# A change to a kernel

A Trainium2 kernel in raw Bass. Each change is traced through the code before it is run; then its result is given, and at the end why.

## The inputs

From the reference program:

~~~python
kernel_name = 'mk_seq_postln_d2_jaxref_r4_0bd434'
~~~

The reference program's inputs, by name, type and shape:

~~~text
L0_attn_x: float32 [2, 2048, 256]
L0_attn_W_in: float32 [1024, 256]
L0_attn_W_conv: float32 [512, 1, 4]
L0_attn_W_xproj: float32 [48, 512]
L0_attn_W_dt: float32 [512, 16]
L0_attn_b_dt: float32 [512]
L0_attn_A_log: float32 [512, 16]
L0_attn_D: float32 [512]
L0_attn_W_out: float32 [256, 512]
L0_ffn_W_in: float32 [2040, 256]
L0_ffn_b_in: float32 [2040]
L0_ffn_W_out: float32 [256, 2040]
L1_attn_Wq: float32 [256, 1024]
L1_attn_Wk: float32 [256, 256]
L1_attn_Wv: float32 [256, 256]
L1_attn_Wo: float32 [1024, 256]
L1_ffn_gate_w: float32 [64, 256]
L1_ffn_w_gate: float32 [64, 192, 256]
L1_ffn_w_up: float32 [64, 192, 256]
L1_ffn_w_down: float32 [64, 256, 192]
~~~

## The kernel

This version passes the check below. Parts that the changes do not touch are left out, as marked.

~~~python
# ... lines 1 to 4 stand in the diff
ACT = mybir.ActivationFunctionType
F32 = mybir.dt.float32
F32R = mybir.dt.float32r
P = 128
BATCH, LENGTH, DM = 2, 2048, 256
TOKENS = BATCH * LENGTH
KD = DM // P
class Tally:
    def __init__(self, sem, per=1, ahead=0):
        self.sem, self.per, self.ahead = sem, per, ahead
    def credit(self, eng):
        eng.sem_inc(self.sem, self.ahead * self.per)
    def at(self, rnd, k=None):
        return (rnd + self.ahead) * self.per + (self.per if k is None else k)
def mamba(nc, x_T, W_inT, conv_w, W_xprojT, W_dtT, b_dt, A_log, D_skip, sel_bc, ident, y_scr):
    DI, NST, RANK, TAPS = 512, 16, 16, 4
    DB = DI // P
    TC = 512
    CHUNKS = TOKENS // TC
    PER_SEQ = LENGTH // TC
    NBC = RANK + 2 * NST
    LOW = 64
# ... lines 27 to 39 stand in the diff
            return ctx.enter_context(nc.sbuf_tensor(name, shape, dt))
        def pb(name, shape):
            return ctx.enter_context(nc.psum_tensor(name, shape, F32))
        def tally(name, per=1, ahead=0):
            sems.append(nc.alloc_semaphore(name))
            return Tally(sems[-1], per, ahead)
        w_in = sb("w_in", [P, KD, 2 * DI])
        w_xp = sb("w_xp", [P, DB, PARTS])
        w_dt = sb("w_dt", [RANK, DI])
        taps = sb("taps", [P, DB, TAPS])
        dt_bias = sb("dt_bias", [P, DB])
        a_log = sb("a_log", [P, DB, NST])
        neg_a = sb("neg_a", [P, DB, NST])
        d_skip = sb("d_skip", [P, DB])
        sel = sb("sel", [PARTS, 2 * NST, P], F32R)
        idn = sb("idn1", [P, P])
        skip = sb("skip", [P, DB, P])
        xt = sb("xt", [P, 2, KD, TC])
# ... lines 58 to 79 stand in the diff
        xt_ld = [tally("xt_ld0", 16), tally("xt_ld1", 16)]
        sel_ready = tally("sel_ready")
# ... lines 82 to 111 stand in the diff
            def load(sem, *pairs):
                for dst, src in pairs:
                    with nc.allow_non_contiguous_dma(reason="small vectors, once"):
                        sp_eng.dma_start(dst, src).then_inc(sem, 16)
            load(front_ld.sem,
                 (w_in[:, :, :], W_inT.rearrange("(k p) n -> p k n", p=P)),
                 (taps[:, :, :], conv_w.rearrange("(d p) t -> p d t", p=P)))
            load(xt_ld[0].sem, (xt[:, 0, :, :], xT_view[:, :, 0:TC]))
            load(consts.sem,
# ... lines 121 to 123 left out
                 (w_dt[:, :], W_dtT),
                 (dt_bias[:, :], b_dt.rearrange("(d p) -> p d", p=P)),
                 (d_skip[:, :], D_skip.rearrange("(d p) -> p d", p=P)),
                 (idn[:, :], ident),
                 (sel_in[:, 0:NST, :], sel_bc[:, 0:NST, :]),
                 (sel_in[:, NST:, :], sel_bc[:, NST:, :]))
# ... lines 130 to 380 stand in the diff
                if t > 1:
                    pool.wait_ge(conv_step.sem, conv_step.at(k - 1, j * (TAPS - 1) + t - 1))
                nc.gpsimd.tensor_tensor(xc[:, k % 2, j, :], xc[:, k % 2, j, :], tapped[:, j % 2, t - 1, :],
                                        ALU.add).then_inc(conv_step.sem, 1)
            def halo(k):
                pool.wait_ge(tap_done.sem, tap_done.at(k))
                pool.sem_inc(pool_seen.sem)
                if (k + 1) % PER_SEQ:
                    ins = nc.gpsimd.tensor_copy(xraw[:, :, 0:TAPS - 1], xraw[:, :, TC:])
                else:
                    ins = nc.gpsimd.memset(xraw[:, :, 0:TAPS - 1], 0.0)
                ins.then_inc(halo_done.sem, 1)
            pool.wait_ge(consts.sem, 16 * CONSTS)
# ... lines 394 to 427 stand in the diff
                            ins = nc.vector.scalar_tensor_tensor(xc[:, 0, j, :], xraw[:, j, t:t + TC], taps[:, j, t:t + 1],
                                                                 xc[:, 0, j, :], ALU.mult, ALU.add)
                        ins.then_inc(tap_done.sem, 1)
            def low_parts(k):
# ... lines 432 to 491 stand in the diff
NT = TOKENS // P
def tree_ffn(nc, y_scr, x_rows, W_outT, F_inT, F_bias, F_outT, ident, x2_rows, x2_T):
    DI, PAR, DEPTH = 512, 8, 7
    NODES = 2 ** (DEPTH + 1) - 1
    WIDTH = PAR * NODES
    DB = DI // P
    LB = 4
    LC = WIDTH // LB
    NB = -(-WIDTH // P)
    TAIL = WIDTH - (NB - 1) * P
# ... lines 502 to 506 left out
    with ExitStack() as ctx:
        def sb(name, shape, dt=F32):
            return ctx.enter_context(nc.sbuf_tensor(name, shape, dt))
        def pb(name, shape):
            return ctx.enter_context(nc.psum_tensor(name, shape, F32))
        def tally(name, per=1, ahead=0):
            sems.append(nc.alloc_semaphore(name))
            return Tally(sems[-1], per, ahead)
# ... lines 515 to 518 left out
        idn = sb("idn2", [P, P])
# ... lines 520 to 536 left out
        ps_l = pb("ps_l", [P, LB, 512])
        ps_o = pb("ps_o", [P, 512])
        ps_d = pb("ps_d", [P, 512])
        ps_t = pb("ps_t", [P, 2, 4, P])
# ... lines 541 to 574 left out
        def _(sp):
# ... lines 576 to 578 left out
            load(0, slice(0, P))
            for dst, src, ready in (
                (w_out[:, :, :], W_outT.rearrange("(d p) n -> p d n", p=P), front_ld),
                (idn[:, :], ident, front_ld),
                (f_in[:, :, :], F_inT.rearrange("(k p) n -> p k n", p=P), consts),
                (f_bias[:, :], F_bias.rearrange("(o n) -> o n", o=1).to_broadcast((P, WIDTH)), consts),
            ):
                sp.dma_start(dst, src).then_inc(ready.sem, 16)
            load(1, slice(P, 2 * P))
# ... lines 588 to 595 left out
            load(0, slice(2 * P, 3 * P))
            with sp.Fori(0, NT // 2) as i:
                ahead = [sp.snap(((2 * i + s + 3) % NT) * P) for s in range(2)]
                here = [sp.snap((2 * i + s) * P) for s in range(2)]
                prev = [sp.snap(((2 * i + s + NT - 1) % NT) * P) for s in range(2)]
                for s in range(2):
# ... lines 602 to 605 left out
                    sp.dma_start(x2T_view[:, :, bass.ds(prev[s], P)], x2T[:, 1 - s, :, :]).then_inc(x2T_out[1 - s].sem, 16)
# ... lines 607 to 618 left out
        def _(pe):
# ... lines 620 to 625 left out
            def turn(t, use, blocks):
                pe.wait_ge(tr_ev.sem, tr_ev.at(t, use - 1))
                for b, (rows, src) in enumerate(blocks):
                    last = nc.tensor.transpose(ps_t[0:rows, use % 2, b, :], src, idn[:, :])
# ... lines 630 to 641 left out
            def nodes_out(t, s):
                pe.wait_ge(masked.sem, masked.at(t))
                flat = acts[:, s, :, :].rearrange("p a n -> p (a n)")
                for g in range(TG + 1):
                    if g < TG:
                        blocks = [(min(P, WIDTH - b * P), flat[:, b * P:min((b + 1) * P, WIDTH)]) for b in range(4 * g, 4 * g + 4)]
                        turn(t, 1 + g, blocks)
# ... lines 649 to 666 left out
            for k in range(KD):
                last = nc.tensor.transpose(ps_t[:, 1, k, :], x1[:, 0, k * P:(k + 1) * P], idn[:, :])
# ... lines 669 to 684 left out
        def _(act):
            def take(t, use, dst, src):
                act.wait_ge(tr_ps.sem, tr_ps.at(t, use + 1))
                return nc.scalar.activation(dst, src, ACT.Copy)
            def take_x(step, use, dst):
                take(step, use, dst, ps_t[:, use % 2, 0:KD, :]).then_inc(tr_ev.sem, 1)
            def gate(t, s, first=False):
# ... lines 692 to 694 left out
                nc.scalar.activation(acts[:, s, :, :], lg[:, s, :, :], ACT.Silu).then_inc(silu_done.sem, 1)
            def take_nodes(t, s):
                act.wait_ge(fo_ps.sem, fo_ps.at(t - 1))
                for g in range(TG):
                    whole = 4 if g < TG - 1 else 3
                    ins = take(t, 1 + g, mT[:, 4 * g:4 * g + whole, :], ps_t[:, (1 + g) % 2, 0:whole, :])
                    if whole < 4:
                        ins = nc.scalar.activation(mT[0:TAIL, NB - 1, :], ps_t[0:TAIL, (1 + g) % 2, 3, :], ACT.Copy)
                    ins.then_inc(tr_ev.sem, 1)
# ... lines 704 to 706 left out
            nc.scalar.activation(x1T[:, 0, :, :], ps_t[:, 1, 0:KD, :], ACT.Copy).then_inc(tr_ev.sem, 1)
# ... lines 708 to 719 left out
        def _(pool):
# ... lines 721 to 736 left out
        def _(dve):
# ... lines 738 to 742 left out
            def norm1(t, s, first=False):
# ... lines 744 to 751 left out
                nc.vector.tensor_scalar(x1[:, s, :], r1[:, s, :], mv[:, 0, 0:1], rstd[:, 0, :], ALU.subtract,
                                        ALU.mult).then_inc(x1_ready.sem, 1)
                dve.wait_ge(x1_ready.sem, x1_ready.at(t))
            def path(t, s):
# ... lines 756 to 760 left out
                for d in range(DEPTH):
# ... lines 762 to 766 left out
                    nc.vector.scalar_tensor_tensor(kids[:, :, :, 1], lg[:, s, :, lo:lo + n], 0.0, here, ALU.is_gt,
                                                   ALU.mult).then_inc(tree.sem, 1)
# ... lines 769 to 772 left out
                nc.vector.tensor_tensor(acts[:, s, :, :], acts[:, s, :, :], reach[:, s, :, :], ALU.mult).then_inc(masked.sem, 1)
# ... lines 774 to 776 left out
            def norm2(t, s, i):
# ... lines 778 to 785 left out
                nc.vector.tensor_scalar(x2[:, s, :], r2[:, :], mv[:, 1, 0:1], rstd[:, 1, :], ALU.subtract,
                                        ALU.mult).then_inc(x2_ready.sem, 1)
# ... lines 788 to 807 left out
HEADS, KV, HD = 16, 4, 64
GROUP = HEADS // KV
def qkv(nc, x2_T, Wqk, Wv, rope_q, rope_k, q_scr, k_scr, v_scr):
    TC = 512
    CHUNKS = TOKENS // TC
# ... lines 813 to 818 left out
    with ExitStack() as ctx:
        def sb(name, shape, dt=F32):
            return ctx.enter_context(nc.sbuf_tensor(name, shape, dt))
        def pb(name, shape):
            return ctx.enter_context(nc.psum_tensor(name, shape, F32))
        def tally(name, per=1, ahead=0):
            sems.append(nc.alloc_semaphore(name))
            return Tally(sems[-1], per, ahead)
# ... lines 827 to 834 left out
        ps_qk = pb("ps_qk", [P, 2, 2, TC])
# ... lines 836 to 838 left out
        xt_ld = [tally("xt3_ld0"), tally("xt3_ld1")]
# ... lines 840 to 849 left out
        def _(sp):
            sp.dma_start(xt[:, 0, :, :], xT_view[:, :, 0:TC]).then_inc(xt_ld[0].sem, 16)
# ... lines 852 to 854 left out
            for half in range(2):
                cols = slice(half * LENGTH // 2, (half + 1) * LENGTH // 2)
                for kind, src in enumerate((rope_q, rope_k)):
                    sp.dma_start(rope[:, kind, :, cols], src[:, :, cols]).then_inc(rope_ld[half].sem, 16)
                if half == 0:
                    sp.dma_start(xt[:, 1, :, :], xT_view[:, :, TC:2 * TC]).then_inc(xt_ld[1].sem, 16)
# ... lines 861 to 887 left out
        def _(pe):
# ... lines 889 to 908 left out
        def _(act):
# ... lines 910 to 917 left out
        def _(dve):
            odd_done.credit(dve)
            dve.wait_ge(rope_ld[0].sem, 32)
            with dve.Fori(0, CHUNKS // 2) as i:
                pos = [dve.snap(((2 * i + s) % (CHUNKS // 2)) * TC) for s in range(2)]
                dve.wait_ge(rope_ld[1].sem, rope_ld[1].at(i % 2 - 1))
                for s in range(2):
                    c = 2 * i + s
                    for p in range(PAIRS):
                        slot = (s * PAIRS + p) % 2
                        kind = p // KV
# ... lines 929 to 941 left out
def attention(nc, q_scr, k_scr, v_scr, ident, causal, attn):
    BAND = 4
    QT = LENGTH // P
    BANDS = QT // BAND
    CW = 512
    CB = CW // P
    UNITS = [(BANDS - 1 - k, k) for k in range(BANDS // 2)]
    NU = len(UNITS)
    CHUNKS = [[(s, j, c) for s in unit for j in range(BAND) for c in range(s + 1)] for unit in UNITS]
    GROUPS = [[(s, kb) for s in unit for kb in range(CB * (s + 1))] for unit in UNITS]
    STEPS = len(CHUNKS[0])
# ... lines 953 to 957 left out
    RING = 5
# ... lines 959 to 971 left out
    def blocks(s, j, c):
        return CB if c < s else j + 1
    def place(k, s, j, kb):
# ... lines 975 to 978 left out
    def use(k, g):
        return k * TURNS + g + (g > FOLD[k])
# ... lines 981 to 986 left out
    with ExitStack() as ctx:
        def sb(name, shape, dt=F32):
            return ctx.enter_context(nc.sbuf_tensor(name, shape, dt))
        def pb(name, shape):
            return ctx.enter_context(nc.psum_tensor(name, shape, F32))
        def tally(name, per=1, ahead=0):
            sems.append(nc.alloc_semaphore(name))
            return Tally(sems[-1], per, ahead)
        idn = sb("idn3", [P, P])
# ... lines 996 to 1053 left out
        def _(sp):
# ... lines 1055 to 1108 left out
        def _(pe):
# ... lines 1110 to 1129 left out
            def weigh(hx, group, k, g):
                s, kb = GROUPS[k][g]
                lo = max(0, kb - BAND * s) * P
                pe.wait_ge(t_out.sem, t_out.at(hx, use(k, g) + 1))
                if kb == 0:
                    pe.wait_ge(o_ev.sem, o_ev.at(hx, 2 * k + (s == UNITS[k][1])))
                if kb % BAND == 0:
                    pe.wait_ge(v_set.sem, v_set.at(group, V_ORDER.index(kb // BAND) + 1))
                for part in range(2):
                    last = nc.tensor.matmul(ps_o[:, lo:], vbuf[:, kb, :, :],
                                            probsT[:, g % SLOTS, part, lo:],
                                            start=kb == 0 and part == 0, stop=kb == BAND * s + BAND - 1 and part == 1)
                last.then_inc(pv_done.sem, 1)
# ... lines 1143 to 1189 left out
        def _(pool):
# ... lines 1191 to 1243 left out
        def _(act):
# ... lines 1245 to 1291 left out
        def _(dve):
# ... lines 1293 to 1370 left out
def route(nc, attn, x2_rows, Wo, gate_wT, ident, before, iota_e, v_first, base, e_base, iota_g, incl, no_place,
# ... lines 1372 to 1374 left out
    STEPS = 9
    sems = []
    with ExitStack() as ctx:
        def sb(name, shape, dt=F32):
            return ctx.enter_context(nc.sbuf_tensor(name, shape, dt))
        def pb(name, shape):
            return ctx.enter_context(nc.psum_tensor(name, shape, F32))
        def tally(name, per=1, ahead=0):
            sems.append(nc.alloc_semaphore(name))
            return Tally(sems[-1], per, ahead)
        w_o = sb("w_o", [P, AB, DM])
        w_g = sb("w_g", [P, KD, EXPERTS])
        idn = sb("idn4", [P, P])
# ... lines 1388 to 1390 left out
        at = sb("at", [P, 2, AD])
# ... lines 1392 to 1720 left out
        def sb(name, shape, dt=F32):
            return ctx.enter_context(nc.sbuf_tensor(name, shape, dt))
        def pb(name, shape):
            return ctx.enter_context(nc.psum_tensor(name, shape, F32))
        def tally(name, per=1, ahead=0):
            sems.append(nc.alloc_semaphore(name))
            return Tally(sems[-1], per, ahead)
        idn = sb("idn5", [P, P])
# ... lines 1729 to 1732 left out
        place = sb("place", [P, 2, 1], I32)
# ... lines 1734 to 1747 left out
        ps_y = pb("ps_y5", [P, 2, 512])
# ... lines 1749 to 1767 left out
        y_out = [tally("y5_out0", 16), tally("y5_out1", 16)]
# ... lines 1769 to 1956 left out
        def sb(name, shape, dt=F32):
            return ctx.enter_context(nc.sbuf_tensor(name, shape, dt))
        def tally(name, per=1, ahead=0):
            sems.append(nc.alloc_semaphore(name))
            return Tally(sems[-1], per, ahead)
# ... lines 1962 to 2069 left out
def constants():
# ... lines 2071 to 2073 left out
    RANK, NST = 16, 16
    n = np.arange(2 * NST)
    sel = np.zeros((64 + RANK + 2 * NST, 2 * NST, P), f)
# ... lines 2077 to 2120 left out
~~~

## The check

Each version is built for the chip and then run in the instruction-level simulator with its race detector on. The run must end, and the outputs must be finite and agree with the reference within bounds. A version can fail by a data race, a semaphore race, a deadlock, NaN or inf, wrong values, a read of memory that it has not written, or a refusal by the build. The simulator fills memory that was never written with NaN and refuses most reads of bytes that still belong to an earlier tile.

## Change 1, to the kernel above

~~~diff
--- before.py
+++ after.py
@@ -1,4 +1,5 @@
 from contextlib import ExitStack
+import itertools
 import concourse.bass as bass
 from concourse import mybir
 from concourse.alu_op_type import AluOpType as ALU
@@ -27,13 +28,26 @@
     PARTS = LOW + NBC
     HALVES = 2
     DH = DB // HALVES
-    XP, DT, Z = DB, DB + 1, 2 * DB + 1
-    USES = 3 * DB + 1
-    ADD_AT = (1, 2, 2, 3, 3, 4, 4, 5, 5, 6, 6, 7)
-    SKIP_AT, SILU_AT, XP_AT, DT_AT, Z_AT, DELTA_AT = 5, 8, 9, 10, 12, 14
-    SOFT_AT = (12, 13, 14)
+    STEPS = HALVES * NST
+    UNITS = CHUNKS * STEPS
+    RING, DRIVES = 3, 3
+    FIRST_USES, USES = 2 * DB + 1 + DH, 3 * DB + 1
+    B_AHEAD = 4
+    X_AT, Z1_AT, XP_AT, LOW_AT, DT_AT, Z0_AT = (1, 3, 5, 7), (9, 11), 18, 20, (21, 23, 25, 27), (29, 31)
+    TAP_AT = tuple(3 * j + 3 + h for j in range(DB) for h in range(2))
+    ADD_AT = tuple(3 * j + a for j in range(DB) for a in (5, 6, 6))
+    SILU_X_AT, SILU_Z1_AT, SILU_Z0_AT = (14, 16), 22, 2
+    SOFT_AT, DELTA_AT = (24, 28), (27, 31)
+    U1_AT, U0_AT = 2, 29
     y_out_view = y_scr.rearrange("(d p) t -> p d t", p=P)
     xT_view = x_T.rearrange("(k p) t -> p k t", p=P)
+    def use_of(kind, k, j=0):
+        if kind == "z1":
+            return FIRST_USES + USES * k + (DB if k + 1 < CHUNKS else 0) + j - DH
+        place = {"x": 0, "xp": DB, "dt": DB + 1, "z0": 2 * DB + 1}[kind] + j
+        if k == 0:
+            return place
+        return FIRST_USES + USES * (k - 1) + place + (DH if kind != "x" else 0)
     sems = []
     with ExitStack() as ctx:
         def sb(name, shape, dt=F32):
@@ -58,22 +72,23 @@
         xraw = sb("xraw", [P, DB, TC + TAPS - 1])
         tapped = sb("tapped", [P, 2, TAPS - 1, TC])
         xc = sb("xc", [P, 2, DB, TC])
-        sz = sb("sz", [P, 2, DB, TC])
+        sz = sb("sz", [P, DB, TC])
         dbc = sb("dbc", [PARTS, 2, TC], F32R)
-        dt_in = sb("dt_in", [RANK, 2, TC])
-        sp = sb("sp", [P, DB, TC])
+        dt_in = sb("dt_in", [RANK, TC])
+        sp = sb("sp", [P, DH, TC])
         delta = sb("delta", [P, 2, DB, TC])
-        u = sb("u", [P, 2, DB, TC])
-        dBx = sb("dBx", [P, 2, DB, TC])
-        h = sb("h", [P, 2, DB, TC])
-        hc = sb("hc", [P, 2, DB, TC])
-        b_sb = sb("b_sb", [P, 2, 1, TC])
-        yg = sb("yg", [P, DB, TC])
+        u = sb("u", [P, DB, TC])
+        dBx = sb("dBx", [P, DRIVES, DH, TC])
+        h = sb("h", [P, 2, DH, TC])
+        hc = sb("hc", [P, 2, DH, TC])
+        b_all = sb("b_all", [P, NST, TC])
+        yg = sb("yg", [P, HALVES, DH, TC])
         h_in = sb("h_in", [P, NST, DB])
-        sel_in = hc[0:PARTS, :, :, :].rearrange("p s d t -> p (s d t)").rearrange("p (n q) -> p n q", q=P)
-        ps_y = pb("ps_y", [P, DB, TC])
-        ps_a = pb("ps_a", [P, 2, TC])
-        ps_bc = pb("ps_bc", [P, 1, TC])
+        sel_in = b_all[0:PARTS, :, :].rearrange("p n t -> p (n t)")[:, 0:2 * NST * P].rearrange("p (n q) -> p n q", q=P)
+        ps_y = pb("ps_y", [P, DH, TC])
+        ps_a = pb("ps_a", [P, RING, TC])
+        ps_b = pb("ps_b", [P, TC])
+        ps_c = pb("ps_c", [P, 1, TC])
         ps_f = pb("ps_f", [P, TC])
         front_ld = tally("front_ld", 32)
         consts = tally("consts")
@@ -82,30 +97,35 @@
         zeroed = tally("zeroed")
         nega_step = tally("nega_step")
         skip_ready = tally("skip_ready", DB)
-        front_ps = tally("front_ps", USES)
-        front_ev = tally("front_ev", USES)
+        front_ps = tally("front_ps")
+        front_ev = tally("front_ev")
         high_done = tally("high_done")
         tap_done = tally("tap_done", DB * TAPS)
         conv_step = tally("conv_step", DB * (TAPS - 1))
         halo_done = tally("halo_done")
-        xc_ready = tally("xc_ready")
-        sz_ready = tally("sz_ready")
+        xc_ready = tally("xc_ready", HALVES)
+        sz_ready = tally("sz_ready", HALVES)
         sp_step = tally("sp_step", 3)
-        delta_ready = tally("delta_ready")
+        delta_ready = tally("delta_ready", HALVES)
         u_ready = tally("u_ready", HALVES)
         b_ready = tally("b_ready", NST)
         b_taken = tally("b_taken", NST)
-        c_ready = tally("c_ready", NST)
-        dA_ready = tally("dA_ready", NST * DB)
-        dbx_done = tally("dbx_done", NST * HALVES)
-        scan_done = tally("scan_done", NST * DB)
-        carry_done = tally("carry_done", NST)
+        c_ready = tally("c_ready")
+        dA_ready = tally("dA_ready", DH)
+        dbx_done = tally("dbx_done")
+        scan_done = tally("scan_done", DH)
+        carry_done = tally("carry_done")
         pool_seen = tally("pool_seen1")
-        hc_done = tally("hc_done", NST)
-        reduce_done = tally("reduce_done", NST)
-        ygated = tally("ygated")
-        y_out = tally("y_out", 16)
+        hc_done = tally("hc_done")
+        reduce_done = tally("reduce_done")
+        ygated = tally("ygated", HALVES)
+        y_out = [tally("y_out0", 16), tally("y_out1", 16)]
         CONSTS = 9
+        def parts_of(q):
+            return q // STEPS, q // NST % HALVES, q % NST
+        def carries(q):
+            return q // STEPS % PER_SEQ < PER_SEQ - 1
+        carry_no = list(itertools.accumulate([int(carries(q)) for q in range(UNITS)]))
         block = ctx.enter_context(nc.Block())
         @block.sync
         def _(sp_eng):
@@ -130,251 +150,253 @@
             load(xt_ld[1].sem, (xt[:, 1, :, :], xT_view[:, :, TC:2 * TC]))
             for c in range(CHUNKS):
                 if c + 2 < CHUNKS:
-                    sp_eng.wait_ge(front_ps.sem, front_ps.at(c))
+                    sp_eng.wait_ge(front_ps.sem, use_of("z1", c, DB - 1) + 1)
                     load(xt_ld[c % 2].sem, (xt[:, c % 2, :, :], xT_view[:, :, (c + 2) * TC:(c + 3) * TC]))
-                sp_eng.wait_ge(ygated.sem, ygated.at(c))
-                sp_eng.dma_start(y_out_view[:, :, c * TC:(c + 1) * TC], yg[:, :, :]).then_inc(y_out.sem, 16)
-            sp_eng.wait_ge(y_out.sem, y_out.at(CHUNKS - 1))
+                for hv in range(HALVES):
+                    sp_eng.wait_ge(ygated.sem, ygated.at(c, hv + 1))
+                    sp_eng.dma_start(y_out_view[:, hv * DH:(hv + 1) * DH, c * TC:(c + 1) * TC],
+                                     yg[:, hv, :, :]).then_inc(y_out[hv].sem, 16)
+            for hv in range(HALVES):
+                sp_eng.wait_ge(y_out[hv].sem, y_out[hv].at(CHUNKS - 1))
         @block.tensor
         def _(pe):
-            def use(k, j):
-                if k or j:
-                    pe.wait_ge(front_ev.sem, front_ev.at(k, j))
-            def in_proj(k, j, part):
-                use(k, j)
+            def freed(use):
+                if use:
+                    pe.wait_ge(front_ev.sem, use)
+            def in_proj(use, k, part):
+                freed(use)
                 for kd in range(KD):
                     last = nc.tensor.matmul(ps_f[:, :], w_in[:, kd, part * P:(part + 1) * P], xt[:, k % 2, kd, :],
                                             start=kd == 0, stop=kd == KD - 1)
                 last.then_inc(front_ps.sem, 1)
             def x_proj(k):
-                use(k, XP)
+                freed(use_of("xp", k))
                 pe.wait_ge(xc_ready.sem, xc_ready.at(k))
                 for d in range(DB):
                     last = nc.tensor.matmul(ps_f[0:PARTS, :], w_xp[:, d, :], xc[:, k % 2, d, :],
                                             start=d == 0, stop=d == DB - 1)
                 last.then_inc(front_ps.sem, 1)
             def dt_proj(k, d):
-                use(k, DT + d)
-                nc.tensor.matmul(ps_f[:, :], w_dt[:, d * P:(d + 1) * P], dt_in[:, k % 2, :],
+                freed(use_of("dt", k, d))
+                nc.tensor.matmul(ps_f[:, :], w_dt[:, d * P:(d + 1) * P], dt_in[:, :],
                                  start=True, stop=True).then_inc(front_ps.sem, 1)
             def spread_b(c, n):
                 if n == 0:
-                    pe.wait_ge(front_ev.sem, front_ev.at(c, XP + 1))
-                nc.tensor.matmul(ps_bc[:, 0, :], sel[:, n, :], dbc[:, c % 2, :],
-                                 start=True, stop=True).then_inc(b_ready.sem, 1)
-            def spread_c(c, n):
-                nc.tensor.matmul(ps_bc[:, 0, :], sel[:, NST + n, :], dbc[:, c % 2, :],
+                    pe.wait_ge(front_ev.sem, use_of("xp", c) + 1)
+                if c or n:
+                    pe.wait_ge(b_taken.sem, b_taken.at(c, n))
+                nc.tensor.matmul(ps_b[:, :], sel[:, n, :], dbc[:, c % 2, :], start=True, stop=True).then_inc(b_ready.sem, 1)
+            def spread_c(q):
+                c, _, n = parts_of(q)
+                nc.tensor.matmul(ps_c[:, 0, :], sel[:, NST + n, :], dbc[:, c % 2, :],
                                  start=True, stop=True).then_inc(c_ready.sem, 1)
-            def skip_part(c):
-                for d in range(DB):
-                    nc.tensor.matmul(ps_y[:, d, :], skip[:, d, :], xc[:, c % 2, d, :], start=False, stop=False)
-            def sum_states(c, n, blocks):
-                for d in blocks:
-                    last = nc.tensor.matmul(ps_y[:, d, :], idn[:, :], hc[:, n % 2, d, :],
-                                            start=n == 0, stop=n == NST - 1)
-                if blocks[-1] == DB - 1:
-                    last.then_inc(reduce_done.sem, 1)
+            def sum_states(q):
+                c, hv, n = parts_of(q)
+                if n == 0 and q:
+                    pe.wait_ge(ygated.sem, ygated.at(0, HALVES * c + hv))
+                for i in range(DH):
+                    last = nc.tensor.matmul(ps_y[:, i, :], idn[:, :], hc[:, q % 2, i, :], start=n == 0, stop=n == NST - 1)
+                last.then_inc(reduce_done.sem, 1)
+                if n == 1:
+                    for i in range(DH):
+                        d = hv * DH + i
+                        nc.tensor.matmul(ps_y[:, i, :], skip[:, d, :], xc[:, c % 2, d, :], start=False, stop=False)
             pe.wait_ge(front_ld.sem, 32)
             pe.wait_ge(xt_ld[0].sem, 16)
             for j in range(DB):
-                in_proj(0, j, j)
+                in_proj(use_of("x", 0, j), 0, j)
             pe.wait_ge(zeroed.sem, 2)
             pe.wait_ge(consts.sem, 16 * CONSTS)
             x_proj(0)
             for d in range(DB):
                 dt_proj(0, d)
-            pe.wait_ge(sel_ready.sem, 2)
-            spread_b(0, 0)
-            pe.wait_ge(b_taken.sem, b_taken.at(0, 1))
-            spread_b(0, 1)
-            pe.wait_ge(b_taken.sem, b_taken.at(0, 2))
-            spread_c(0, 0)
-            for j in range(DB):
-                in_proj(0, Z + j, DB + j)
+                if d == 0:
+                    pe.wait_ge(sel_ready.sem, 2)
+                    spread_c(0)
+                spread_b(0, d)
+            for j in range(DH):
+                in_proj(use_of("z0", 0, j), 0, DB + j)
             pe.wait_ge(skip_ready.sem, DB)
-            for c in range(CHUNKS):
-                k = c + 1
-                for n in range(NST):
-                    g = c * NST + n
-                    ahead = g + 2
-                    pe.wait_ge(hc_done.sem, g + 1)
-                    if ahead < CHUNKS * NST:
-                        spread_b(ahead // NST, ahead % NST)
-                    if k < CHUNKS:
-                        if n == 0:
-                            pe.wait_ge(xt_ld[k % 2].sem, 16 * (k // 2 + 1))
-                        if n < 2:
-                            in_proj(k, 2 * n, 2 * n)
-                        elif n in (DT_AT, DT_AT + 1):
-                            dt_proj(k, 2 * (n - DT_AT))
-                    if n == 0 and c:
-                        pe.wait_ge(ygated.sem, ygated.at(c - 1))
-                    sum_states(c, n, range(0, DH))
-                    if g + 1 < CHUNKS * NST:
-                        if ahead < CHUNKS * NST:
-                            pe.wait_ge(b_taken.sem, ahead + 1)
-                        spread_c((g + 1) // NST, (g + 1) % NST)
-                    sum_states(c, n, range(DH, DB))
-                    if n == SKIP_AT:
-                        skip_part(c)
-                    if k < CHUNKS:
-                        if n < 2:
-                            in_proj(k, 2 * n + 1, 2 * n + 1)
-                        elif n == XP_AT:
-                            x_proj(k)
-                        elif n in (DT_AT, DT_AT + 1):
-                            dt_proj(k, 2 * (n - DT_AT) + 1)
-                        elif n >= Z_AT:
-                            in_proj(k, Z + n - Z_AT, DB + n - Z_AT)
+            for q in range(UNITS):
+                c, hv, n = parts_of(q)
+                k, v = c + 1, q % STEPS
+                if hv == 0 and n + B_AHEAD < NST:
+                    spread_b(c, n + B_AHEAD)
+                elif hv and k < CHUNKS and n + B_AHEAD >= NST:
+                    spread_b(k, n + B_AHEAD - NST)
+                if v in Z1_AT:
+                    j = DH + Z1_AT.index(v)
+                    in_proj(use_of("z1", c, j), c, DB + j)
+                if k < CHUNKS:
+                    if v in X_AT:
+                        j = X_AT.index(v)
+                        if j == 0:
+                            pe.wait_ge(xt_ld[k % 2].sem, xt_ld[k % 2].at(k // 2))
+                        in_proj(use_of("x", k, j), k, j)
+                    elif v == XP_AT:
+                        x_proj(k)
+                    elif v in DT_AT:
+                        dt_proj(k, DT_AT.index(v))
+                    elif v in Z0_AT:
+                        j = Z0_AT.index(v)
+                        in_proj(use_of("z0", k, j), k, DB + j)
+                pe.wait_ge(hc_done.sem, hc_done.at(q))
+                if q + 1 < UNITS:
+                    spread_c(q + 1)
+                sum_states(q)
         @block.scalar
         def _(act):
-            def evac(k, j):
-                act.wait_ge(front_ps.sem, front_ps.at(k, j + 1))
-                if j < DB:
-                    if k:
-                        act.wait_ge(halo_done.sem, halo_done.at(k - 1))
-                    ins = nc.scalar.activation(xraw[:, j, TAPS - 1:], ps_f[:, :], ACT.Copy)
-                elif j == XP:
-                    nc.scalar.activation(dt_in[:, k % 2, :], ps_f[0:RANK, :], ACT.Copy)
-                    nc.scalar.activation(dbc[:, k % 2, :], ps_f[0:PARTS, :], ACT.Copy).then_inc(high_done.sem, 1)
-                    return
-                elif j < Z:
-                    ins = nc.scalar.activation(delta[:, k % 2, j - DT, :], ps_f[:, :], ACT.Identity,
-                                               bias=dt_bias[:, j - DT:j - DT + 1])
-                else:
-                    if k > 1:
-                        act.wait_ge(ygated.sem, ygated.at(k - 2))
-                    ins = nc.scalar.activation(sz[:, k % 2, j - Z, :], ps_f[:, :], ACT.Copy)
-                ins.then_inc(front_ev.sem, 1)
+            def exp_tables():
+                nc.scalar.preload_act_table_set("natural_log_exp_and_others")
+            def evac_x(k, j):
+                act.wait_ge(front_ps.sem, use_of("x", k, j) + 1)
+                if k:
+                    act.wait_ge(halo_done.sem, halo_done.at(k - 1))
+                nc.scalar.activation(xraw[:, j, TAPS - 1:], ps_f[:, :], ACT.Copy).then_inc(front_ev.sem, 1)
+            def evac_xp(k):
+                act.wait_ge(front_ps.sem, use_of("xp", k) + 1)
+                nc.scalar.activation(dt_in[:, :], ps_f[0:RANK, :], ACT.Copy)
+                nc.scalar.activation(dbc[:, k % 2, :], ps_f[0:PARTS, :], ACT.Copy).then_inc(high_done.sem, 1)
+            def evac_dt(k, d):
+                act.wait_ge(front_ps.sem, use_of("dt", k, d) + 1)
+                nc.scalar.activation(delta[:, k % 2, d, :], ps_f[:, :], ACT.Identity,
+                                     bias=dt_bias[:, d:d + 1]).then_inc(front_ev.sem, 1)
+            def evac_z(kind, k, j):
+                act.wait_ge(front_ps.sem, use_of(kind, k, j) + 1)
+                if k:
+                    act.wait_ge(ygated.sem, ygated.at(k - 1, j // DH + 1))
+                nc.scalar.activation(sz[:, j, :], ps_f[:, :], ACT.Copy).then_inc(front_ev.sem, 1)
             def tap(k, j, t):
-                act.wait_ge(front_ev.sem, front_ev.at(k, j + 1))
+                act.wait_ge(front_ev.sem, use_of("x", k, j) + 1)
                 if j >= 2 and t == 1:
                     act.wait_ge(conv_step.sem, conv_step.at(k - 1, (j - 1) * (TAPS - 1)))
                 nc.scalar.activation(tapped[:, j % 2, t - 1, :] if t else xc[:, k % 2, j, :], xraw[:, j, t:t + TC],
                                      ACT.Copy, scale=taps[:, j, t:t + 1]).then_inc(tap_done.sem, 1)
-            def silu_xc(k):
+            def silu_x(k, hv):
+                blocks = slice(hv * DH, (hv + 1) * DH)
                 if k:
-                    act.wait_ge(conv_step.sem, conv_step.at(k - 1))
-                nc.scalar.activation(xc[:, k % 2, :, :], xc[:, k % 2, :, :], ACT.Silu).then_inc(xc_ready.sem, 1)
-            def silu_z(k):
-                act.wait_ge(front_ev.sem, front_ev.at(k, USES))
-                nc.scalar.activation(sz[:, k % 2, :, :], sz[:, k % 2, :, :], ACT.Silu).then_inc(sz_ready.sem, 1)
-            def softplus(k, part):
+                    act.wait_ge(conv_step.sem, conv_step.at(k - 1, (hv + 1) * DH * (TAPS - 1)))
+                nc.scalar.activation(xc[:, k % 2, blocks, :], xc[:, k % 2, blocks, :], ACT.Silu).then_inc(xc_ready.sem, 1)
+            def silu_z(c, hv):
+                blocks = slice(hv * DH, (hv + 1) * DH)
+                act.wait_ge(front_ev.sem, use_of("z1" if hv else "z0", c, (hv + 1) * DH - 1) + 1)
+                nc.scalar.activation(sz[:, blocks, :], sz[:, blocks, :], ACT.Silu).then_inc(sz_ready.sem, 1)
+            def softplus(k, hv, part):
+                rnd = HALVES * k + hv
                 if part == 0:
-                    act.wait_ge(front_ev.sem, front_ev.at(k, Z))
-                    if k:
-                        act.wait_ge(delta_ready.sem, delta_ready.at(k - 1))
-                    ins = nc.scalar.activation(sp[:, :, :], delta[:, k % 2, :, :], ACT.Abs)
+                    act.wait_ge(front_ev.sem, use_of("dt", k, (hv + 1) * DH - 1) + 1)
+                    if rnd:
+                        act.wait_ge(delta_ready.sem, rnd)
+                    ins = nc.scalar.activation(sp[:, :, :], delta[:, k % 2, hv * DH:(hv + 1) * DH, :], ACT.Abs)
                 elif part == 1:
-                    act.wait_ge(sp_step.sem, sp_step.at(k, 1))
+                    act.wait_ge(sp_step.sem, sp_step.at(rnd, 1))
                     ins = nc.scalar.activation(sp[:, :, :], sp[:, :, :], ACT.Exp, scale=-1.0)
                 else:
-                    act.wait_ge(sp_step.sem, sp_step.at(k, 2))
+                    act.wait_ge(sp_step.sem, sp_step.at(rnd, 2))
                     ins = nc.scalar.activation(sp[:, :, :], sp[:, :, :], ACT.Ln, bias=1.0)
                 ins.then_inc(sp_step.sem, 1)
-            def take_b(g):
-                act.wait_ge(b_ready.sem, g + 1)
-                if g >= 2:
-                    act.wait_ge(dbx_done.sem, HALVES * (g - 1))
-                nc.scalar.activation(b_sb[:, g % 2, 0, :], ps_bc[:, 0, :], ACT.Copy).then_inc(b_taken.sem, 1)
-            def decay(g, d):
-                c, n = g // NST, g % NST
-                if n == 0 and d == 0:
-                    act.wait_ge(delta_ready.sem, delta_ready.at(c))
-                s = g * DB + d
-                if s >= 2:
-                    act.wait_ge(scan_done.sem, s - 1)
-                nc.scalar.activation(ps_a[:, s % 2, :], delta[:, c % 2, d, :], ACT.Exp,
+            def take_b(c, n):
+                act.wait_ge(b_ready.sem, b_ready.at(c, n + 1))
+                if c:
+                    act.wait_ge(dbx_done.sem, STEPS * (c - 1) + NST + n + 1)
+                nc.scalar.activation(b_all[:, n, :], ps_b[:, :], ACT.Copy).then_inc(b_taken.sem, 1)
+            def decay(s):
+                if s >= UNITS * DH:
+                    return
+                c, hv, n = parts_of(s // DH)
+                d = hv * DH + s % DH
+                if n == 0 and s % DH == 0:
+                    act.wait_ge(delta_ready.sem, delta_ready.at(c, hv + 1))
+                if s >= RING:
+                    act.wait_ge(scan_done.sem, s - RING + 1)
+                nc.scalar.activation(ps_a[:, s % RING, :], delta[:, c % 2, d, :], ACT.Exp,
                                      scale=neg_a[:, d, n:n + 1]).then_inc(dA_ready.sem, 1)
-            def carry(g):
-                act.wait_ge(scan_done.sem, DB * (g + 1))
-                nc.scalar.activation(h_in[:, g % NST, :], h[:, g % 2, :, TC - 1], ACT.Copy).then_inc(carry_done.sem, 1)
+            def carry(q):
+                _, hv, n = parts_of(q)
+                act.wait_ge(scan_done.sem, scan_done.at(q))
+                nc.scalar.activation(h_in[:, n, hv * DH:(hv + 1) * DH], h[:, q % 2, :, TC - 1], ACT.Copy).then_inc(carry_done.sem, 1)
             act.wait_ge(zeroed.sem, 2)
             for j in range(DB):
-                evac(0, j)
+                evac_x(0, j)
             act.wait_ge(tap_done.sem, DB * TAPS)
-            silu_xc(0)
+            for hv in range(HALVES):
+                silu_x(0, hv)
+            exp_tables()
             act.wait_ge(consts.sem, 16 * CONSTS)
             nc.scalar.activation(neg_a[:, :, :], a_log[:, :, :], ACT.Exp).then_inc(nega_step.sem, 1)
             act.wait_ge(nega_step.sem, 1)
             nc.scalar.activation(neg_a[:, :, :], neg_a[:, :, :], ACT.Copy, scale=-1.0).then_inc(nega_step.sem, 1)
             act.wait_ge(nega_step.sem, 2)
-            for j in range(XP, Z):
-                evac(0, j)
-            for part in range(3):
-                softplus(0, part)
-            take_b(0)
-            take_b(1)
-            decay(0, 0)
-            decay(0, 1)
+            evac_xp(0)
+            for hv in range(HALVES):
+                for d in range(hv * DH, (hv + 1) * DH):
+                    evac_dt(0, d)
+                    take_b(0, d)
+                for part in range(3):
+                    softplus(0, hv, part)
+                if hv == 0:
+                    for s in range(RING):
+                        decay(s)
             for d in range(DB):
                 nc.scalar.activation(skip[:, d, :], idn[:, :], ACT.Copy, scale=d_skip[:, d:d + 1]).then_inc(skip_ready.sem, 1)
-            for j in range(Z, USES):
-                evac(0, j)
-            for c in range(CHUNKS):
-                k = c + 1
-                for n in range(NST):
-                    g = c * NST + n
-                    more = g + 1 < CHUNKS * NST
-                    front = k < CHUNKS
-                    decay(g, 2)
-                    if n == 0 and c:
-                        evac(c, USES - 1)
-                    if front:
-                        if n in (1, 2):
-                            evac(k, 2 * n - 2)
-                        elif n == DT_AT:
-                            evac(k, XP)
-                        elif n in (DT_AT + 1, DT_AT + 2):
-                            evac(k, DT + 2 * (n - DT_AT - 1))
-                        elif n > Z_AT:
-                            evac(k, Z + n - Z_AT - 1)
-                    decay(g, 3)
-                    if more:
-                        decay(g + 1, 0)
-                    if front:
-                        if n in (1, 2):
-                            evac(k, 2 * n - 1)
-                        elif n in (DT_AT + 1, DT_AT + 2):
-                            evac(k, DT + 2 * (n - DT_AT - 1) + 1)
-                    if more:
-                        decay(g + 1, 1)
-                    if c % PER_SEQ < PER_SEQ - 1:
-                        carry(g)
-                    if front:
-                        if n in (1, 2):
-                            for t in range(2):
-                                tap(k, 0, 2 * (n - 1) + t)
-                        elif n in (3, 4, 5):
-                            for t in range(TAPS):
-                                tap(k, n - 2, t)
-                        elif n in SOFT_AT:
-                            softplus(k, n - SOFT_AT[0])
-                    if n == SILU_AT:
-                        if front:
-                            silu_xc(k)
-                        silu_z(c)
-                    if g + 2 < CHUNKS * NST:
-                        take_b(g + 2)
+            evac_z("z0", 0, 0)
+            for q in range(UNITS):
+                c, hv, n = parts_of(q)
+                k, v = c + 1, q % STEPS
+                decay(DH * q + RING)
+                if v == 0:
+                    evac_z("z0", c, DH - 1)
+                if v - 1 in Z1_AT:
+                    evac_z("z1", c, DH + Z1_AT.index(v - 1))
+                if k < CHUNKS:
+                    if v - 1 in X_AT:
+                        evac_x(k, X_AT.index(v - 1))
+                    elif v - 1 in DT_AT:
+                        evac_dt(k, DT_AT.index(v - 1))
+                    elif v - 1 == Z0_AT[0]:
+                        evac_z("z0", k, 0)
+                    if v - 1 == XP_AT:
+                        evac_xp(k)
+                decay(DH * q + RING + 1)
+                if carries(q):
+                    carry(q)
+                if hv == 0 and n + B_AHEAD < NST:
+                    take_b(c, n + B_AHEAD)
+                elif hv and k < CHUNKS and n + B_AHEAD >= NST:
+                    take_b(k, n + B_AHEAD - NST)
+                if v == SILU_Z0_AT:
+                    silu_z(c, 0)
+                    exp_tables()
+                if v == SILU_Z1_AT:
+                    silu_z(c, 1)
+                    exp_tables()
+                if k < CHUNKS:
+                    if v in TAP_AT:
+                        i = TAP_AT.index(v)
+                        for t in range(2):
+                            tap(k, i // 2, 2 * (i % 2) + t)
+                    if v in SILU_X_AT:
+                        silu_x(k, SILU_X_AT.index(v))
+                        exp_tables()
+                    for half, at in enumerate(SOFT_AT):
+                        if 0 <= v - at < 3:
+                            softplus(k, half, v - at)
         @block.gpsimd
         def _(pool):
-            def drive(g, half):
-                c = g // NST
-                blocks = slice(half * DH, (half + 1) * DH)
-                if half == 0:
-                    pool.wait_ge(b_taken.sem, g + 1)
-                    if g >= 2:
-                        pool.wait_ge(scan_done.sem, DB * (g - 1))
-                if g % NST == 0:
-                    pool.wait_ge(u_ready.sem, u_ready.at(c, half + 1))
-                nc.gpsimd.tensor_tensor(dBx[:, g % 2, blocks, :], u[:, c % 2, blocks, :],
-                                        b_sb[:, g % 2, :, :].to_broadcast((P, DH, TC)), ALU.mult).then_inc(dbx_done.sem, 1)
-            def make_u(k, half):
-                blocks = slice(half * DH, (half + 1) * DH)
-                if half == 0:
-                    pool.wait_ge(delta_ready.sem, delta_ready.at(k))
-                    pool.wait_ge(xc_ready.sem, xc_ready.at(k))
-                nc.gpsimd.tensor_tensor(u[:, k % 2, blocks, :], delta[:, k % 2, blocks, :], xc[:, k % 2, blocks, :],
+            def drive(q):
+                c, hv, n = parts_of(q)
+                pool.wait_ge(b_taken.sem, b_taken.at(c, n + 1))
+                if q >= DRIVES:
+                    pool.wait_ge(scan_done.sem, scan_done.at(q - DRIVES))
+                if n == 0:
+                    pool.wait_ge(u_ready.sem, u_ready.at(c, hv + 1))
+                nc.gpsimd.tensor_tensor(dBx[:, q % DRIVES, :, :], u[:, hv * DH:(hv + 1) * DH, :],
+                                        b_all[:, n:n + 1, :].to_broadcast((P, DH, TC)), ALU.mult).then_inc(dbx_done.sem, 1)
+            def make_u(k, hv):
+                blocks = slice(hv * DH, (hv + 1) * DH)
+                pool.wait_ge(delta_ready.sem, delta_ready.at(k, hv + 1))
+                pool.wait_ge(xc_ready.sem, xc_ready.at(k, hv + 1))
+                nc.gpsimd.tensor_tensor(u[:, blocks, :], delta[:, k % 2, blocks, :], xc[:, k % 2, blocks, :],
                                         ALU.mult).then_inc(u_ready.sem, 1)
             def add_tap(k, j, t):
                 pool.wait_ge(tap_done.sem, tap_done.at(k, j * TAPS + t + 1))
@@ -394,34 +416,32 @@
             for part in range(2):
                 half = slice(part * NST, (part + 1) * NST)
                 nc.gpsimd.tensor_copy(sel[:, half, :], sel_in[:, half, :]).then_inc(sel_ready.sem, 1)
-            for half in range(HALVES):
-                make_u(0, half)
-                drive(0, half)
-            for c in range(CHUNKS):
+            halo(0)
+            make_u(0, 0)
+            drive(0)
+            drive(1)
+            for q in range(UNITS):
+                c, v = q // STEPS, q % STEPS
                 k = c + 1
-                for n in range(NST):
-                    g = c * NST + n
-                    if n == NST - 1:
-                        for half in range(HALVES):
-                            if k < CHUNKS:
-                                make_u(k, half)
-                                drive(g + 1, half)
-                    else:
-                        for half in range(HALVES):
-                            drive(g + 1, half)
-                    if k < CHUNKS:
-                        if n == 0:
-                            halo(c)
-                        for i, at in enumerate(ADD_AT):
-                            if at == n:
-                                add_tap(k, i // (TAPS - 1), i % (TAPS - 1) + 1)
+                if q + 2 < UNITS:
+                    drive(q + 2)
+                if v == U1_AT:
+                    make_u(c, 1)
+                if k < CHUNKS:
+                    if v == U0_AT:
+                        make_u(k, 0)
+                    if v == U0_AT - 1:
+                        halo(k)
+                    for i, at in enumerate(ADD_AT):
+                        if at == v:
+                            add_tap(k, i // (TAPS - 1), i % (TAPS - 1) + 1)
         @block.vector
         def _(dve):
             def first_taps():
                 for t in range(TAPS):
                     for j in range(DB):
                         if t == 0:
-                            dve.wait_ge(front_ev.sem, front_ev.at(0, j + 1))
+                            dve.wait_ge(front_ev.sem, j + 1)
                             ins = nc.vector.tensor_scalar(xc[:, 0, j, :], xraw[:, j, 0:TC], taps[:, j, 0:1], None, ALU.mult)
                         else:
                             dve.wait_ge(tap_done.sem, (t - 1) * DB + j + 1)
@@ -432,60 +452,60 @@
                 dve.wait_ge(high_done.sem, high_done.at(k))
                 nc.vector.tensor_tensor(dbc[LOW:PARTS, k % 2, :], ps_f[LOW:PARTS, :], dbc[LOW:PARTS, k % 2, :].bitcast(F32),
                                         ALU.subtract).then_inc(front_ev.sem, 1)
-            def make_delta(k):
-                dve.wait_ge(sp_step.sem, sp_step.at(k))
-                nc.vector.scalar_tensor_tensor(delta[:, k % 2, :, :], delta[:, k % 2, :, :], 0.0, sp[:, :, :],
+            def make_delta(k, hv):
+                blocks = slice(hv * DH, (hv + 1) * DH)
+                dve.wait_ge(sp_step.sem, sp_step.at(HALVES * k + hv))
+                nc.vector.scalar_tensor_tensor(delta[:, k % 2, blocks, :], delta[:, k % 2, blocks, :], 0.0, sp[:, :, :],
                                                ALU.max, ALU.add).then_inc(delta_ready.sem, 1)
-            def scan(g):
-                c, n = g // NST, g % NST
+            def scan(q):
+                c, hv, n = parts_of(q)
                 first = c % PER_SEQ == 0
                 if not first:
-                    dve.wait_ge(carry_done.sem, carry_done.at(c - 1 - c // PER_SEQ, n + 1))
-                if g >= 2 and (g - 2) // NST % PER_SEQ < PER_SEQ - 1:
-                    prev = (g - 2) // NST
-                    dve.wait_ge(carry_done.sem, carry_done.at(prev - prev // PER_SEQ, (g - 2) % NST + 1))
-                for d in range(DB):
-                    s = g * DB + d
+                    dve.wait_ge(carry_done.sem, carry_no[q - STEPS])
+                if q >= 2 and carries(q - 2):
+                    dve.wait_ge(carry_done.sem, carry_no[q - 2])
+                dve.wait_ge(dbx_done.sem, dbx_done.at(q))
+                for i in range(DH):
+                    s, d = q * DH + i, hv * DH + i
                     dve.wait_ge(dA_ready.sem, s + 1)
-                    if d % DH == 0:
-                        dve.wait_ge(dbx_done.sem, HALVES * g + d // DH + 1)
-                    nc.vector.tensor_tensor_scan(h[:, g % 2, d, :], ps_a[:, s % 2, :], dBx[:, g % 2, d, :],
+                    nc.vector.tensor_tensor_scan(h[:, q % 2, i, :], ps_a[:, s % RING, :], dBx[:, q % DRIVES, i, :],
                                                  0.0 if first else h_in[:, n, d:d + 1], ALU.mult, ALU.add
                                                  ).then_inc(scan_done.sem, 1)
-            def weigh(g):
-                dve.wait_ge(c_ready.sem, g + 1)
-                dve.wait_ge(scan_done.sem, DB * (g + 1))
-                if g >= 2:
-                    dve.wait_ge(reduce_done.sem, g - 1)
-                nc.vector.tensor_tensor(hc[:, g % 2, :, :], h[:, g % 2, :, :], ps_bc[:, :, :].to_broadcast((P, DB, TC)),
+            def weigh(q):
+                dve.wait_ge(c_ready.sem, c_ready.at(q))
+                dve.wait_ge(scan_done.sem, scan_done.at(q))
+                if q >= 2:
+                    dve.wait_ge(reduce_done.sem, reduce_done.at(q - 2))
+                nc.vector.tensor_tensor(hc[:, q % 2, :, :], h[:, q % 2, :, :], ps_c[:, :, :].to_broadcast((P, DH, TC)),
                                         ALU.mult).then_inc(hc_done.sem, 1)
-            def gate_out(c):
-                dve.wait_ge(reduce_done.sem, reduce_done.at(c))
+            def gate_out(c, hv):
+                dve.wait_ge(reduce_done.sem, STEPS * c + NST * (hv + 1))
                 if c:
-                    dve.wait_ge(y_out.sem, y_out.at(c - 1))
-                dve.wait_ge(sz_ready.sem, sz_ready.at(c))
-                nc.vector.tensor_tensor(yg[:, :, :], ps_y[:, :, :], sz[:, c % 2, :, :], ALU.mult).then_inc(ygated.sem, 1)
+                    dve.wait_ge(y_out[hv].sem, y_out[hv].at(c - 1))
+                dve.wait_ge(sz_ready.sem, sz_ready.at(c, hv + 1))
+                nc.vector.tensor_tensor(yg[:, hv, :, :], ps_y[:, :, :], sz[:, hv * DH:(hv + 1) * DH, :],
+                                        ALU.mult).then_inc(ygated.sem, 1)
             nc.vector.memset(xraw[:, :, 0:TAPS - 1], 0.0).then_inc(zeroed.sem, 1)
             nc.vector.memset(w_xp[:, :, NBC:LOW], 0.0).then_inc(zeroed.sem, 1)
             dve.wait_ge(zeroed.sem, 2)
             dve.wait_ge(front_ld.sem, 32)
             first_taps()
             low_parts(0)
-            make_delta(0)
-            dve.wait_ge(sel_ready.sem, 2)
-            for c in range(CHUNKS):
-                k = c + 1
-                for n in range(NST):
-                    g = c * NST + n
-                    scan(g)
-                    if n == 0 and c:
-                        gate_out(c - 1)
-                    if k < CHUNKS and n == DT_AT:
+            for hv in range(HALVES):
+                make_delta(0, hv)
+            for q in range(UNITS):
+                c, hv, n = parts_of(q)
+                k, v = c + 1, q % STEPS
+                scan(q)
+                if n == 0 and q:
+                    gate_out(c if hv else c - 1, 1 - hv)
+                if k < CHUNKS:
+                    if v == LOW_AT:
                         low_parts(k)
-                    weigh(g)
-                    if k < CHUNKS and n == DELTA_AT:
-                        make_delta(k)
-            gate_out(CHUNKS - 1)
+                    if v in DELTA_AT:
+                        make_delta(k, DELTA_AT.index(v))
+                weigh(q)
+            gate_out(CHUNKS - 1, 1)
     nc.clear_and_free_semaphores(sems)
     nc.all_engine_barrier()
 EPS = 1e-5
~~~

### Trace

1. Hunks in diff order.
 - An `itertools` import.
 - Schedule constants and `use_of`.
 - Buffers: `sz`, `dt_in`, `u` go to one copy; `sp`, `h`, `hc` are halved; `dBx` gets 3 slots; `b_all` replaces `b_sb`; `sel_in` moves from `hc` to `b_all`; PSUM becomes `ps_y`, `ps_a`, `ps_b`, `ps_c`, `ps_f`.
 - Tallies re-counted, `y_out` split in two, `parts_of`, `carries` and `carry_no` added.
 - Sync changed to chunks and halves; PE, ACT, Pool and DVE rewritten over 256 units q = (chunk, half, state). Table preloads are added, and `halo` moves.

2. Space. PSUM: 2+3+1+1+1 = 8 banks, exactly full. SBUF: the growth is `b_all` at 32768 bytes, but the named tiles total 189584 bytes per partition: 12640 for small weights, 16384 `sel`, 2560 `idn` and `skip`, 8192 `xt`, 8240 `xraw`, 12288 `tapped`, 16384 `xc`, 8192 `sz`, 4096 `dbc`, 2048 `dt_in`, 4096 `sp`, 16384 `delta`, 8192 `u`, 12288 `dBx`, 16384 `h` and `hc`, 32768 `b_all`, 8192 `yg`, 256 `h_in`. That is under about 208 KiB.

3. `use_of` against PE order. Chunk 0: x 0..3, xp 4, dt 5..8, z0 9,10, so `FIRST_USES`=11. Loop chunk 0: x(1) 11..14 at v=1,3,5,7; z1(0) = 11+4+0 = 15,16 at v=9,11; xp(1) 17 at 18; dt 18..21 at 21..27; z0 22,23 at 29,31. x(2) starts at 24. Chunk 7: z0(7) is 100,101 and z1(7) = 11+91 = 102,103. The numbering has no gap or clash.

4. `front_ev` is incremented by ACT and by DVE (`low_parts`). Can a wait be met by the wrong one? Each use's matmul waits `freed(use)`, so every earlier eviction is counted before the next use exists. The order is total.

5. `xt`: the load of chunk c+2 waits `use_of("z1", c, DB - 1) + 1`, 17 for c=0, the last reader of slot 0. x(2) waits `xt_ld[0].at(1)` = 32. That load precedes the `ygated` waits of its own chunk, so it does not close a cycle. z1(7) reads slot 1, which nothing reloads.

6. `sel_in` now aliases `b_all`. Could `take_b(0,0)` overwrite the source early? It waits `b_ready`, raised by `spread_b(0,0)` after PE's `pe.wait_ge(sel_ready.sem, 2)`. Both copies are complete. The view is 16·512 = 8192 elements, cut to 4096. `hc` no longer aliases, so DVE's removed `sel_ready` wait is not needed.

7. `dbc` and `dt_in`. `spread_c(0)` has no own `front_ev` wait, but `dt_proj(0,0)` waited `freed(5)`, which includes `low_parts(0)`. Single `dt_in`: `evac_xp(k)` follows ACT's `front_ps` waits for every dt use of k-1. For `dbc[k%2]`, the `front_ps` count of `x_proj(k)` follows all spreads of k-2, and the Trainium skill states that matmuls complete in program order.

8. b path. `take_b(c,n)` waits `dbx_done` ≥ 32(c-1)+16+n+1, exactly the drive of unit (c-1,1,n), its last reader. Chunk 1, n=0 waits 17 at v=28; PE's `spread_b(1,0)` waits `b_taken` 16. Takes run n=4..15 at v=0..11 and n=0..3 of the next chunk at v=28..31, the same as PE's order. Drive(32) at Pool v=30 needs the take at v=28. It closes.

9. `u`, single copy. `make_u(c,1)` at v=2 overwrites what drive(32c-1) read; Pool's preceding drive(32c+4) waited `scan_done.at(32c+1)`, and that scan follows all earlier `dbx_done`. `make_u(k,0)` at v=29 comes 15 trips after drive(32c+15). The read side: drive(32k) at v=30 waits `u_ready.at(k,1)` = 2k+1, and the order of makes gives that count. So the Pool cores' lack of a mutual barrier does not matter here.

10. Scan ring. `decay(s)` waits `scan_done` ≥ s-2, so s-3 is finished; `ps_a` slots are separate banks. At ACT trip q, s = 2q+3 and 2q+4 need only unit q's scans, and unit q+1 needs up to 2q+3. `dBx[q%3]` waits `scan_done.at(q-3)`. Last: s ≥ 512 returns. `carry_no[q-32]` at q=32 is carry_no[0]=1; at q=128 chunk 4 is first, so no wait, and `carries(126)` is false. `h[q%2]` waits the carry of q-2.

11. `ps_y`. Unit q with n=0 waits `ygated` ≥ 2c+hv. q=16 waits 1, from `gate_out(0,0)`, which DVE issues before `weigh(16)` and which waits `reduce_done` 16. Is it a cycle? PE reaches sum_states(15) on `hc_done` 16 and has already issued spread_c(16), so no. Skip matmuls at n=1 follow the `start` matmul and precede n=15's increment. `ps_c` is rewritten only after `hc_done.at(q)`, so DVE has stopped reading that bank.

12. `sz`, one copy. z0(k,0) evicted at v=30 waits `ygated` 2c+1 (gate at v=16); z1(c) at v=10,12 waits 2c (gate at v=0). `silu_z(c,0)` at v=2 and `(c,1)` at v=22 precede gates at v=16 and next v=0. `sz_ready` counts 2c+1, 2c+2 match. `yg` halves wait their own `y_out`.

13. Convolution. Evictions at v=2,4,6,8; taps at 3,4 / 6,7 / 9,10 / 12,13; adds at 5,6,6 up to 14,15,15; silu at 14 waits conv_step 6 (Pool v=9), at 16 waits 12 (v=15). x_proj at 18 waits `xc_ready` 2(k+1). `halo(0)` waits `tap_done` 16; `halo(1)` at v=28 waits 32, after ACT v=13. evac_x(k) waits halo count k. `xc[k%2]` taps overwrite skip-matmul inputs of k-2, but a later `front_ps` wait covers them.

14. Softplus: dt evictions at 22,24,26,28; parts at 24..26 and 28..30; `make_delta` at 27 and 31. Abs of half 1 at v=28 waits `delta_ready` ≥ 2k+1, raised at DVE v=27. DVE 27 needs decays from ACT ≤ 26. decay(64) at q=30 needs delta_ready 3, already raised. Every cross wait points to an earlier trip or an earlier place in the same trip. At the start, decay(0..2) wait `delta_ready` 1, and DVE makes it from softplus(0,0).

15. `preload_act_table_set("natural_log_exp_and_others")`. The Trainium skill names this set as holding exp and ln, with cheap functions in every set, and says a pass loads a set before each activation needing one. It does not name the builder method; this is the one open point. Operands elsewhere are legal: Pool touches no PSUM, and the scan and `weigh` each have one PSUM tensor.

16. Weighing. No fault was found. The riskiest new access is `take_b` rewriting `b_all[n]` for the next chunk while half 1 still drives; it is closed by `act.wait_ge(dbx_done.sem, STEPS * (c - 1) + NST + n + 1)`. The forecast is that it passes, with a small reserve for the preload call.

Verdict before the run: it passes the check (chance of passing: 88 in 100).

### Result

The version passed the check.

## Why change 1 passed

A near version deadlocked:

~~~text
DeadlockException: Deadlock detected!
simulate(): machine quiescent with 42 timeline(s) still parked — deadlock:
  core 0 I-169: parked on SemWait { wait: SyncWait { sync_type: semaphore, id: 109, ant_name: Some("front_ev"), wait_mode: sem_ge_imm, wait_value: Some(13), wait_reg: None }, receive_overhead_ns: 29 }
  core 0 I-1846: parked on SemWait { wait: SyncWait { sync_type: semaphore, id: 108, ant_name: Some("front_ps"), wait_mode: sem_ge_imm, wait_value: Some(14), wait_reg: None }, receive_overhead_ns: 4 }
[cut]
~~~

From that version to this one:

~~~diff
--- before.py
+++ after.py
@@ -43,8 +43,10 @@
     xT_view = x_T.rearrange("(k p) t -> p k t", p=P)
     def use_of(kind, k, j=0):
-        place = {"z1": j - DH, "x": DH + j, "xp": DH + DB, "dt": DH + DB + 1 + j, "z0": DH + 2 * DB + 1 + j}[kind]
         if kind == "z1":
-            return FIRST_USES + USES * k + place
-        return (place - DH) if k == 0 else FIRST_USES + USES * (k - 1) + place
+            return FIRST_USES + USES * k + (DB if k + 1 < CHUNKS else 0) + j - DH
+        place = {"x": 0, "xp": DB, "dt": DB + 1, "z0": 2 * DB + 1}[kind] + j
+        if k == 0:
+            return place
+        return FIRST_USES + USES * (k - 1) + place + (DH if kind != "x" else 0)
     sems = []
     with ExitStack() as ctx:
~~~

The rule comes from the code. All front products share the single bank `ps_f`, so each one's number in `use_of` must equal its place in PE's issue order. `freed(use)` waits until `front_ev` reaches that number, and ACT waits for `front_ps` at that number plus one.

PE issues `x` of the next chunk at `X_AT` = (1, 3, 5, 7), before `z1` at `Z1_AT` = (9, 11). This version places x(1) at 11..14 and z1(0) at 15, 16 by `(DB if k + 1 < CHUNKS else 0) + j - DH`. The last chunk has no next x, so z1(7) takes 102, 103, right after z0(7) at 100, 101.

The near version used `"z1": j - DH` and `"x": DH + j`, which gives z1(0) 11, 12 and x(1,0) 13. After eleven uses `front_ev` stands at 11, yet PE's first x product of chunk 1 waits for 13, as the message shows (`front_ev`, `wait_value: Some(13)`). ACT's `evac_x(1, 0)` waits for `front_ps` 14, the second printed wait. The z1 products that would supply the missing counts stand behind that wait on PE's queue. The cut waits are likely consequences.

The trace in hindsight. The forecast was right. Step 3 decided it: numbering the uses against PE's trips shows that each number equals its place in PE's issue order, the very property the near version lacked. Steps 4, 13 and 14 lean on it.

Step 9 is false in "comes 15 trips after drive(32c+15)". That drive is issued in trip 32c+13 by `drive(q + 2)`, so `make_u(k, 0)` in trip 32c+29 comes 16 trips later. The conclusion stands, because the preceding drive(32c+31) waits for the scans of unit 32c+28.

Step 15 left the builder method `preload_act_table_set` open. The pass settles that the build accepts it with this set name; its effect on a chip was not run. Step 16 named `b_all` as riskiest, while the demonstrated break lay in the numbering.

To carry over. When products that share one PSUM bank are reordered under absolute semaphore counts, list the producer's issue order for the first, a middle and the last chunk and check that each computed use number equals its place in that list.
